# Weight-unpacking schedule of the NVFP4 feed-forward reworked into slot-counted steps, with buffer pools regrouped

A Trainium2 kernel in Tile, reviewed for correctness before it was run.

## The reference

~~~python
import numpy as np
import jax
import jax.numpy as jnp
def _softmax(x, axis=-1):
    return jax.nn.softmax(x, axis=axis)
def _gelu(x):
    return jax.nn.gelu(x, approximate=True)
def _silu(x):
    return jax.nn.silu(x)
def _sigmoid(x):
    return jax.nn.sigmoid(x)
def _layernorm(x, axis=-1, eps=1e-05):
    m = jnp.mean(x, axis=axis, keepdims=True)
    v = jnp.var(x, axis=axis, keepdims=True)
    return (x - m) / jnp.sqrt(v + eps)
def _scatter_add(tgt, idx, src, axis=0):
    return tgt.at[idx].add(src)
def _segment_sum(src, seg, n):
    return jax.ops.segment_sum(src, seg, n)
kernel_name = 'mk_seq_preln_d1_jaxref_r4_a655c6'
def setup_inputs(seed: int=0):
    np.random.seed(seed)
    _w = jnp.asarray
    def _L0_attn_setup():
        import jax, jax.numpy as jnp
        import numpy as np
        DIM = 512
        HEAD_DIM = 128
        NH = DIM // HEAD_DIM
        CHUNK = 128
        def _forward(x, Wq, bq, Wk, bk, Wv, bv, Wbeta, bbeta, Walpha, balpha):
            B, T, D = x.shape
            H, S, C = (NH, HEAD_DIM, CHUNK)
            q = (x @ Wq + bq).reshape(B, T, H, S)
            k = (x @ Wk + bk).reshape(B, T, H, S)
            v = (x @ Wv + bv).reshape(B, T, H, S)
            k = k / jnp.maximum(jnp.linalg.norm(k, axis=-1, keepdims=True), 1e-12)
            alpha_val = jax.nn.sigmoid(x @ Walpha + balpha).reshape(B, T, H, 1)
            beta = jax.nn.softplus(x @ Wbeta + bbeta).reshape(B, T, H, 1)
            pad = -T % C
            def padt(t):
                return jnp.pad(t, ((0, 0), (0, pad), (0, 0), (0, 0))) if pad else t
            qp, kp, vp = (padt(q), padt(k), padt(v))
            ap, bp = (padt(alpha_val), padt(beta))
            Tp = T + pad
            n = Tp // C
            def ch(t):
                return t.reshape(B, n, C, H, t.shape[-1]).transpose(0, 1, 3, 2, 4)
            qc, kc, vc, bc = (ch(qp), ch(kp), ch(vp), ch(bp))
            cla = jnp.cumsum(jnp.log(ch(ap) + 1e-06), axis=3)
            decay = jnp.exp(cla - jnp.swapaxes(cla, -1, -2))
            causal = jnp.tril(jnp.ones((C, C), dtype=bool))
            decay = jnp.where(causal, decay, 0.0)
            attn = jnp.einsum('bnhcd,bnhed->bnhce', qc, kc) * jnp.swapaxes(bc, -1, -2) * decay
            y_local = jnp.einsum('bnhce,bnhed->bnhcd', attn, vc)
            chunk_decay = jnp.exp(cla)
            cla_end = cla[:, :, :, -1:, :]
            total_decay = jnp.exp(cla_end)
            decay_to_end = jnp.exp(cla_end - cla)
            kw = kc * bc * decay_to_end
            delta = jnp.einsum('bnhcd,bnhce->bnhde', vc, kw)
            state0 = jnp.zeros((B, H, S, S), x.dtype)
            def step(state, inp):
                q_i, yloc_i, cd_i, td_i, d_i = inp
                y_glob = jnp.einsum('bhce,bhde->bhcd', q_i, state) * cd_i
                new_state = state * td_i + d_i
                return (new_state, y_glob + yloc_i)
            xs = (jnp.moveaxis(qc, 1, 0), jnp.moveaxis(y_local, 1, 0), jnp.moveaxis(chunk_decay, 1, 0), jnp.moveaxis(total_decay, 1, 0), jnp.moveaxis(delta, 1, 0))
            final_state, y_chunks = jax.lax.scan(step, state0, xs)
            y = jnp.moveaxis(y_chunks, 0, 1)
            y = y.transpose(0, 1, 3, 2, 4).reshape(B, Tp, D)[:, :T, :]
            surprise = jnp.linalg.norm(y_local, axis=-1).mean(axis=-1)
            surprise = surprise.reshape(B, -1, 1).mean(axis=1, keepdims=True)
            return (y, final_state, surprise, alpha_val)
        def _reference_tuple_inner(x, Wq, bq, Wk, bk, Wv, bv, Wbeta, bbeta, Walpha, balpha):
            return _forward(x, Wq, bq, Wk, bk, Wv, bv, Wbeta, bbeta, Walpha, balpha)
        key = jax.random.key(seed)
        ks = jax.random.split(key, 6)
        B, T = (2, 1024)
        s = 1.0 / np.sqrt(DIM)
        def lin(k, out_dim):
            k1, k2 = jax.random.split(k)
            W = jax.random.uniform(k1, (DIM, out_dim), minval=-s, maxval=s, dtype=jnp.float32)
            b = jax.random.uniform(k2, (out_dim,), minval=-s, maxval=s, dtype=jnp.float32)
            return (W, b)
        Wq, bq = lin(ks[0], NH * HEAD_DIM)
        Wk, bk = lin(ks[1], NH * HEAD_DIM)
        Wv, bv = lin(ks[2], NH * HEAD_DIM)
        Wbeta, bbeta = lin(ks[3], NH)
        Walpha, _ = lin(ks[4], NH)
        balpha = jnp.full((NH,), 2.0, dtype=jnp.float32)
        x = jax.random.normal(ks[5], (B, T, DIM), dtype=jnp.float32)
        return {'x': x, 'Wq': Wq, 'bq': bq, 'Wk': Wk, 'bk': bk, 'Wv': Wv, 'bv': bv, 'Wbeta': Wbeta, 'bbeta': bbeta, 'Walpha': Walpha, 'balpha': balpha}
    _L0_attn_in = _L0_attn_setup()
    def _L0_ffn_setup():
        import jax, jax.numpy as jnp
        import numpy as np
        BLOCK_SIZE = 32
        HIDDEN_SIZE = 512
        MLP_DIM = 4096
        NVFP4_LUT = jnp.array([0.0, 0.5, 1.0, 1.5, 2.0, 3.0, 4.0, 6.0, 0.0, -0.5, -1.0, -1.5, -2.0, -3.0, -4.0, -6.0], dtype=jnp.float32)
        def dequant_nvfp4(W_packed, scales, block=BLOCK_SIZE):
            N = W_packed.shape[0]
            low = W_packed & 15
            high = W_packed >> 4 & 15
            idx = jnp.stack([low, high], axis=-1).reshape(N, -1)
            vals = NVFP4_LUT[idx]
            K = vals.shape[1]
            vals = vals.reshape(N, K // block, block) * scales[:, :, None]
            return vals.reshape(N, K)
        key = jax.random.key(seed)
        ks = jax.random.split(key, 7)
        x = jax.random.normal(ks[0], (4, 32, HIDDEN_SIZE), dtype=jnp.float32)
        gate_W_packed = jax.random.randint(ks[1], (MLP_DIM, HIDDEN_SIZE // 2), 0, 64, dtype=jnp.int32)
        gate_scales = jax.random.uniform(ks[2], (MLP_DIM, HIDDEN_SIZE // BLOCK_SIZE), dtype=jnp.float32) * 0.1 + 0.001
        up_W_packed = jax.random.randint(ks[3], (MLP_DIM, HIDDEN_SIZE // 2), 0, 64, dtype=jnp.int32)
        up_scales = jax.random.uniform(ks[4], (MLP_DIM, HIDDEN_SIZE // BLOCK_SIZE), dtype=jnp.float32) * 0.1 + 0.001
        down_W_packed = jax.random.randint(ks[5], (HIDDEN_SIZE, MLP_DIM // 2), 0, 64, dtype=jnp.int32)
        down_scales = jax.random.uniform(ks[6], (HIDDEN_SIZE, MLP_DIM // BLOCK_SIZE), dtype=jnp.float32) * 0.1 + 0.001
        return {'x': x, 'gate_W_packed': gate_W_packed, 'gate_scales': gate_scales, 'up_W_packed': up_W_packed, 'up_scales': up_scales, 'down_W_packed': down_W_packed, 'down_scales': down_scales}
    _L0_ffn_in = _L0_ffn_setup()
    _d = {'L0_attn_x': _L0_attn_in['x'], 'L0_attn_Wq': _L0_attn_in['Wq'], 'L0_attn_bq': _L0_attn_in['bq'], 'L0_attn_Wk': _L0_attn_in['Wk'], 'L0_attn_bk': _L0_attn_in['bk'], 'L0_attn_Wv': _L0_attn_in['Wv'], 'L0_attn_bv': _L0_attn_in['bv'], 'L0_attn_Wbeta': _L0_attn_in['Wbeta'], 'L0_attn_bbeta': _L0_attn_in['bbeta'], 'L0_attn_Walpha': _L0_attn_in['Walpha'], 'L0_attn_balpha': _L0_attn_in['balpha'], 'L0_ffn_gate_W_packed': _L0_ffn_in['gate_W_packed'], 'L0_ffn_gate_scales': _L0_ffn_in['gate_scales'], 'L0_ffn_up_W_packed': _L0_ffn_in['up_W_packed'], 'L0_ffn_up_scales': _L0_ffn_in['up_scales'], 'L0_ffn_down_W_packed': _L0_ffn_in['down_W_packed'], 'L0_ffn_down_scales': _L0_ffn_in['down_scales']}
    _x0 = _d['L0_attn_x']
    _d['L0_attn_x'] = jax.random.normal(jax.random.fold_in(jax.random.key(seed), 1), (4, 512, 512), dtype=_x0.dtype)
    del _x0
    return _d
def reference(L0_attn_x, L0_attn_Wq, L0_attn_bq, L0_attn_Wk, L0_attn_bk, L0_attn_Wv, L0_attn_bv, L0_attn_Wbeta, L0_attn_bbeta, L0_attn_Walpha, L0_attn_balpha, L0_ffn_gate_W_packed, L0_ffn_gate_scales, L0_ffn_up_W_packed, L0_ffn_up_scales, L0_ffn_down_W_packed, L0_ffn_down_scales):
    def _L0_attn_ref(x, Wq, bq, Wk, bk, Wv, bv, Wbeta, bbeta, Walpha, balpha):
        import jax, jax.numpy as jnp
        import numpy as np
        DIM = 512
        HEAD_DIM = 128
        NH = DIM // HEAD_DIM
        CHUNK = 128
        def _forward(x, Wq, bq, Wk, bk, Wv, bv, Wbeta, bbeta, Walpha, balpha):
            B, T, D = x.shape
            H, S, C = (NH, HEAD_DIM, CHUNK)
            q = (x @ Wq + bq).reshape(B, T, H, S)
            k = (x @ Wk + bk).reshape(B, T, H, S)
            v = (x @ Wv + bv).reshape(B, T, H, S)
            k = k / jnp.maximum(jnp.linalg.norm(k, axis=-1, keepdims=True), 1e-12)
            alpha_val = jax.nn.sigmoid(x @ Walpha + balpha).reshape(B, T, H, 1)
            beta = jax.nn.softplus(x @ Wbeta + bbeta).reshape(B, T, H, 1)
            pad = -T % C
            def padt(t):
                return jnp.pad(t, ((0, 0), (0, pad), (0, 0), (0, 0))) if pad else t
            qp, kp, vp = (padt(q), padt(k), padt(v))
            ap, bp = (padt(alpha_val), padt(beta))
            Tp = T + pad
            n = Tp // C
            def ch(t):
                return t.reshape(B, n, C, H, t.shape[-1]).transpose(0, 1, 3, 2, 4)
            qc, kc, vc, bc = (ch(qp), ch(kp), ch(vp), ch(bp))
            cla = jnp.cumsum(jnp.log(ch(ap) + 1e-06), axis=3)
            decay = jnp.exp(cla - jnp.swapaxes(cla, -1, -2))
            causal = jnp.tril(jnp.ones((C, C), dtype=bool))
            decay = jnp.where(causal, decay, 0.0)
            attn = jnp.einsum('bnhcd,bnhed->bnhce', qc, kc) * jnp.swapaxes(bc, -1, -2) * decay
            y_local = jnp.einsum('bnhce,bnhed->bnhcd', attn, vc)
            chunk_decay = jnp.exp(cla)
            cla_end = cla[:, :, :, -1:, :]
            total_decay = jnp.exp(cla_end)
            decay_to_end = jnp.exp(cla_end - cla)
            kw = kc * bc * decay_to_end
            delta = jnp.einsum('bnhcd,bnhce->bnhde', vc, kw)
            state0 = jnp.zeros((B, H, S, S), x.dtype)
            def step(state, inp):
                q_i, yloc_i, cd_i, td_i, d_i = inp
                y_glob = jnp.einsum('bhce,bhde->bhcd', q_i, state) * cd_i
                new_state = state * td_i + d_i
                return (new_state, y_glob + yloc_i)
            xs = (jnp.moveaxis(qc, 1, 0), jnp.moveaxis(y_local, 1, 0), jnp.moveaxis(chunk_decay, 1, 0), jnp.moveaxis(total_decay, 1, 0), jnp.moveaxis(delta, 1, 0))
            final_state, y_chunks = jax.lax.scan(step, state0, xs)
            y = jnp.moveaxis(y_chunks, 0, 1)
            y = y.transpose(0, 1, 3, 2, 4).reshape(B, Tp, D)[:, :T, :]
            surprise = jnp.linalg.norm(y_local, axis=-1).mean(axis=-1)
            surprise = surprise.reshape(B, -1, 1).mean(axis=1, keepdims=True)
            return (y, final_state, surprise, alpha_val)
        def _reference_tuple_inner(x, Wq, bq, Wk, bk, Wv, bv, Wbeta, bbeta, Walpha, balpha):
            return _forward(x, Wq, bq, Wk, bk, Wv, bv, Wbeta, bbeta, Walpha, balpha)
        return _reference_tuple_inner(x, Wq, bq, Wk, bk, Wv, bv, Wbeta, bbeta, Walpha, balpha)[0]
    def _L0_ffn_ref(x, gate_W_packed, gate_scales, up_W_packed, up_scales, down_W_packed, down_scales):
        import jax, jax.numpy as jnp
        import numpy as np
        BLOCK_SIZE = 32
        HIDDEN_SIZE = 512
        MLP_DIM = 4096
        NVFP4_LUT = jnp.array([0.0, 0.5, 1.0, 1.5, 2.0, 3.0, 4.0, 6.0, 0.0, -0.5, -1.0, -1.5, -2.0, -3.0, -4.0, -6.0], dtype=jnp.float32)
        def dequant_nvfp4(W_packed, scales, block=BLOCK_SIZE):
            N = W_packed.shape[0]
            low = W_packed & 15
            high = W_packed >> 4 & 15
            idx = jnp.stack([low, high], axis=-1).reshape(N, -1)
            vals = NVFP4_LUT[idx]
            K = vals.shape[1]
            vals = vals.reshape(N, K // block, block) * scales[:, :, None]
            return vals.reshape(N, K)
        B, S, H = x.shape
        xt = x.reshape(B * S, H)
        Wg = dequant_nvfp4(gate_W_packed, gate_scales)
        Wu = dequant_nvfp4(up_W_packed, up_scales)
        Wd = dequant_nvfp4(down_W_packed, down_scales)
        gate = jnp.einsum('th,nh->tn', xt, Wg)
        up = jnp.einsum('th,nh->tn', xt, Wu)
        gelu = jnp.tanh(0.7978845608028654 * (gate + 0.044715 * gate ** 3)) * gate * 0.5 + gate * 0.5
        inter = gelu * up
        out = jnp.einsum('tn,hn->th', inter, Wd)
        return out.reshape(B, S, H)
    x = L0_attn_x
    x = x + _L0_attn_ref(_layernorm(x, axis=-1), L0_attn_Wq, L0_attn_bq, L0_attn_Wk, L0_attn_bk, L0_attn_Wv, L0_attn_bv, L0_attn_Wbeta, L0_attn_bbeta, L0_attn_Walpha, L0_attn_balpha)
    x = x + _L0_ffn_ref(_layernorm(x, axis=-1), L0_ffn_gate_W_packed, L0_ffn_gate_scales, L0_ffn_up_W_packed, L0_ffn_up_scales, L0_ffn_down_W_packed, L0_ffn_down_scales)
    return x
_drawn_inputs = setup_inputs
def setup_inputs(seed=0):
    import zlib
    import numpy as np
    out = dict(_drawn_inputs(seed))
    spreads = {'L0_attn_balpha': (2.0, 0.2)}
    factors = {'L0_attn_bbeta': 6.467}
    for name, (base, spread) in spreads.items():
        noise = np.random.default_rng([zlib.crc32(name.encode()), seed]).standard_normal(out[name].shape)
        drawn = base * np.exp(spread * noise) if base else spread * noise
        out[name] = jnp.asarray(drawn.astype(out[name].dtype))
    for name, factor in factors.items():
        out[name] = (out[name] * factor).astype(out[name].dtype)
    return out
~~~

## The kernel before

This version passed the check below.

~~~python
from contextlib import ExitStack
import concourse.bass as bass
import concourse.tile as tile
from concourse import mybir
from concourse.masks import make_identity
from concourse._compat import with_exitstack
F32 = mybir.dt.float32
F32R = mybir.dt.float32r
F16 = mybir.dt.float16
I32 = mybir.dt.int32
U16 = mybir.dt.uint16
AF = mybir.ActivationFunctionType
ALU = mybir.AluOpType
AX = mybir.AxisListType
PSUM = bass.MemoryType.PSUM
DRAM = bass.MemoryType.DRAM
SP = mybir.EngineType.SP
ACT = mybir.EngineType.Activation
P = 128
E12 = 2.0**-12
HI = 1.0 - 2.0**-13
ONE_E = 1.0 + E12
def f32(t):
    return t.bitcast(F32)
@with_exitstack
def tile_gated_linear_attention__then__nvfp4_geglu(
    ctx: ExitStack,
    tc: tile.TileContext,
    x: bass.AP,
    Wq: bass.AP,
    Wk: bass.AP,
    Wv: bass.AP,
    Wab: bass.AP,
    bqT: bass.AP,
    bk: bass.AP,
    bv: bass.AP,
    bab: bass.AP,
    gate_p: bass.AP,
    gate_s: bass.AP,
    up_p: bass.AP,
    up_s: bass.AP,
    down_p: bass.AP,
    down_s: bass.AP,
    out: bass.AP,
):
    nc = tc.nc
    B, T, D = x.shape
    H = D // P
    NCH = T // P
    NT = B * NCH
    KC = D // P
    MLP = gate_p.shape[1]
    MT = MLP // P
    MC = 4
    NH = NT * H
    xf = x.rearrange("b t d -> (b t) d")
    of = out.rearrange("b t d -> (b t) d")
    dram = ctx.enter_context(tc.tile_pool(name="dram", bufs=1, space=DRAM))
    h2d = [
        [dram.tile([KC, P, T], F32, tag=f"h2_{b}_{j}", name=f"h2_{b}_{j}") for j in range(3)]
        for b in range(B)
    ]
    accd = [dram.tile([P, D], F32, tag=f"acc_{t}", name=f"acc_{t}") for t in range(NT)]
    def pool(where, name, bufs, **kw):
        return where.enter_context(tc.tile_pool(name=name, bufs=bufs, reuse_waits="tile", **kw))
    const = pool(ctx, "const", 1)
    raw = pool(ctx, "raw", 2)
    deq = pool(ctx, "deq", 1)
    wgu_a = pool(ctx, "wgu_a", 1)
    wd_a = pool(ctx, "wd_a", 1)
    ident = const.tile([P, P], F32, tag="ident", name="ident")
    make_identity(nc, ident)
    tri = const.tile([P, P], F32, tag="tri", name="tri")
    nc.gpsimd.memset(tri, 1.0)
    nc.gpsimd.affine_select(
        out=tri, in_=tri, compare_op=ALU.is_ge, fill=0.0, base=0,
        pattern=[[1, P]], channel_multiplier=-1,
    )
    negm = const.tile([P, H, P], F32, tag="negm", name="negm")
    nc.gpsimd.memset(negm, 0.0)
    nc.gpsimd.affine_select(
        out=negm, in_=negm, compare_op=ALU.is_ge, fill=-30000.0, base=0,
        pattern=[[0, H], [1, P]], channel_multiplier=-1,
    )
    ones = const.tile([P, P], F32, tag="ones", name="ones")
    nc.gpsimd.memset(ones, 1.0)
    eps_ln = const.tile([P, 1], F32, tag="eps_ln", name="eps_ln")
    nc.gpsimd.memset(eps_ln, 1e-5)
    eps_la = const.tile([P, 1], F32, tag="eps_la", name="eps_la")
    nc.gpsimd.memset(eps_la, 1e-6)
    def dequant(pk, sc, n, w3, key):
        i32 = deq.tile([P, 2, n], I32, tag="i32", name=f"i32_{key}")
        w = deq.tile([P, 2, n], F32, tag="w", name=f"w_{key}")
        wh, wl, wm = w3
        def field(two, shift):
            nc.vector.tensor_scalar(
                i32[:, two, :], pk, shift, 3, ALU.logical_shift_left, ALU.arith_shift_right
            )
        def masked():
            nc.vector.tensor_scalar(i32, i32, -0x72000000, None, ALU.bitwise_and)
        def scaled():
            nc.vector.scalar_tensor_tensor(
                w, i32.bitcast(F16).rearrange("p two (n half) -> p two n half", half=2)[:, :, :, 1],
                16384.0 * 4096.0, sc.unsqueeze(1).to_broadcast([P, 2, n]),
                ALU.mult, ALU.mult,
            )
        return [
            (0.43, lambda: field(0, 28)),
            (0.43, lambda: field(1, 24)),
            (0.86, masked),
            (1.22, scaled),
            (None, lambda: nc.scalar.activation(wh, w, AF.Copy, scale=HI * E12)),
            (1.22, lambda: nc.vector.scalar_tensor_tensor(wl, f32(wh), -4096.0, w, ALU.mult, ALU.add)),
            (None, lambda: nc.gpsimd.tensor_tensor(wm, f32(wh), f32(wl), ALU.subtract)),
        ]
    wgu = {}
    wd = {}
    def gate_up_weights(mt, where):
        cols = slice(mt * P, (mt + 1) * P)
        pk = raw.tile([P, 4 * P], I32, tag="pk", name=f"pk_gu{mt}")
        sc = raw.tile([P, 4 * P], F32, tag="sc", name=f"sc_gu{mt}")
        for i, (pkd, scl) in enumerate(((gate_p, gate_s), (up_p, up_s))):
            nc.sync.dma_start(
                pk[:, i * 2 * P : (i + 1) * 2 * P].rearrange("p (c n) -> p c n", c=2),
                pkd[:, cols].rearrange("(c p) n -> p c n", p=P),
            )
            for c in range(2):
                nc.sync.dma_start(
                    sc[:, (2 * i + c) * P : (2 * i + c + 1) * P],
                    scl[c * 8 : (c + 1) * 8, cols].unsqueeze(1).to_broadcast([8, 16, P]),
                )
        def start():
            wgu[mt] = [where.tile([P, 2, 4 * P], F32R, tag=f"wgu{j}", name=f"wgu{mt}_{j}") for j in range(3)]
            return dequant(pk, sc, 4 * P, wgu[mt], f"gu{mt}")
        return start
    def down_weights(i, where):
        pk = raw.tile([P, D], I32, tag="pk", name=f"pk_d{i}")
        nc.sync.dma_start(pk, down_p[i * P : (i + 1) * P, :])
        sc = raw.tile([P, D], F32, tag="sc", name=f"sc_d{i}")
        nc.sync.dma_start(sc, down_s[i * 8 : (i + 1) * 8, :].unsqueeze(1).to_broadcast([8, 16, D]))
        def start():
            wd[i] = [where.tile([P, 2, D], F32R, tag=f"wd{j}", name=f"wd{i}_{j}") for j in range(3)]
            return dequant(pk, sc, D, wd[i], f"d{i}")
        return start
    with ExitStack() as actx:
        aw = pool(actx, "aw", 1)
        hTp = pool(actx, "hTp", 1)
        xin = pool(actx, "xin", 2 * NCH)
        a1 = pool(actx, "a1", 1)
        a2 = pool(actx, "a2", 2)
        ag = pool(actx, "ag", 1)
        small = pool(actx, "small", 4)
        pp_ = pool(actx, "proj", 2, space=PSUM)
        ps = pool(actx, "aps", 1, space=PSUM)
        def norm_stats(srcs, key):
            n = len(srcs)
            mv = small.tile([P, n, 2], F32, tag="mv", name=f"mv_{key}")
            for i, s in enumerate(srcs):
                st = small.tile([P, 6], F32, tag="st", name=f"st_{key}_{i}")
                nc.vector.bn_stats(st, s)
                nc.vector.bn_aggr(mv[:, i, :], st)
            sd = small.tile([P, n], F32, tag="sd", name=f"sd_{key}")
            nc.scalar.activation(sd, mv[:, :, 1], AF.Sqrt, bias=eps_ln)
            rs = small.tile([P, n], F32, tag="rs", name=f"rs_{key}")
            nc.vector.reciprocal(rs, sd)
            return mv, rs
        def norm_transposed(src, mean, rstd, key):
            hn = a2.tile([P, KC // 2, 2, P], F32, tag="hn", name=f"hn_{key}")
            nc.vector.tensor_scalar(
                hn, src.rearrange("p (c j two) -> p c two j", two=2, j=P),
                mean, rstd, ALU.subtract, ALU.mult,
            )
            tp = ps.tile([P, KC, P], F32, tag="tp", name=f"tp_{key}", bufs=2)
            for k in range(KC):
                nc.tensor.transpose(tp[:, k, :], hn[:, k // 2, k % 2, :], ident)
            return tp
        loads = []
        def load(b, nm):
            got = []
            for n in range(NCH):
                t = b * NCH + n
                xt = xin.tile([P, D], F32, tag="x", name=f"{nm}{t}")
                loads.append(nc.sync.dma_start(xt, xf[t * P : (t + 1) * P, :]).ins)
                got.append(xt)
            return got
        def weights(nm, src, width):
            wt = aw.tile([P, KC, width], F32, tag=f"w{nm}", name=f"w{nm}")
            nc.sync.dma_start(
                wt.rearrange("p (c two) n -> p c two n", two=2),
                src.rearrange("(c p two) n -> p c two n", p=P, two=2),
            )
            return wt
        wab = aw.tile([P, KC, 2 * H], F32, tag="wab", name="wab")
        bq_sb = ag.tile([P, H], F32, tag="bq", name="bq_sb")
        bk_sb = ag.tile([P, D], F32, tag="bk", name="bk_sb")
        bv_sb = ag.tile([P, D], F32, tag="bv", name="bv_sb")
        bab_sb = ag.tile([P, 2 * H], F32, tag="bab", name="bab_sb")
        with tc.manual_schedule(engines={SP, ACT}):
            nc.scalar.dma_start(
                wab.rearrange("p (c two) n -> p c two n", two=2),
                Wab.rearrange("(c p two) n -> p c two n", p=P, two=2),
            )
            nc.scalar.dma_start(bq_sb, bqT)
            nc.scalar.dma_start(bab_sb, bab.partition_broadcast(P))
            xs = {0: load(0, "x")}
            wq = weights("q", Wq, D)
            wk = weights("k", Wk, D)
            nc.sync.dma_start(bk_sb, bk.partition_broadcast(P))
            wv = weights("v", Wv, D)
            nc.sync.dma_start(bv_sb, bv.partition_broadcast(P))
            xs[1] = load(1, "x")
        hT = {}
        def first_norm(b, xs):
            ht = hTp.tile([P, KC, T], F32, tag=f"hT{b}", name=f"hT{b}")
            hT[b] = ht
            mv, rs = norm_stats(xs, f"a{b}")
            for n in range(NCH):
                tp = norm_transposed(xs[n], mv[:, n, 0:1], rs[:, n : n + 1], f"a{b}_{n}")
                nc.scalar.copy(ht[:, :, n * P : (n + 1) * P], tp)
        def gt(nm):
            return ag.tile([P, NH], F32, tag=nm, name=nm)
        def th(a):
            return a.rearrange("p (t h) -> p t h", h=H)
        def gates():
            zps = ps.tile([P, NT, 2 * H], F32, tag="misc", name="zps")
            for t in range(NT):
                b, n = divmod(t, NCH)
                for k in range(KC):
                    nc.tensor.matmul(
                        zps[:, t, :], hT[b][:, k, n * P : (n + 1) * P], wab[:, k, :],
                        start=(k == 0), stop=(k == KC - 1),
                    )
            za, zb = gt("za"), gt("zb")
            for z, o in ((za, 0), (zb, H)):
                nc.vector.tensor_tensor(
                    th(z), zps[:, :, o : o + H],
                    bab_sb[:, o : o + H].unsqueeze(1).to_broadcast([P, NT, H]), ALU.add,
                )
            ea = gt("ea")
            nc.vector.tensor_scalar(za, za, -80.0, None, ALU.max)
            nc.scalar.activation(ea, za, AF.Exp, scale=-1.0)
            az, u, w1, dd, eq, lw, beta = (
                gt("az"), gt("u"), gt("w1"), gt("dd"), gt("eq"), gt("lw"), gt("beta")
            )
            nc.vector.scalar_tensor_tensor(az, zb, -1.0, zb, ALU.mult, ALU.max)
            nc.scalar.activation(u, az, AF.Exp, scale=-1.0)
            nc.vector.tensor_scalar(ea, ea, 1.0, None, ALU.add)
            alpha = gt("alpha")
            nc.vector.reciprocal(alpha, ea)
            la = gt("la")
            nc.scalar.activation(la, alpha, AF.Ln, bias=eps_la)
            nc.vector.tensor_scalar(w1, u, 1.0, None, ALU.add)
            nc.scalar.activation(lw, w1, AF.Ln)
            nc.vector.tensor_scalar(dd, w1, -1.0, None, ALU.add)
            nc.vector.tensor_scalar(eq, dd, 0.0, None, ALU.is_equal)
            nc.vector.tensor_tensor(dd, dd, eq, ALU.add)
            nc.vector.reciprocal(dd, dd)
            nc.vector.tensor_tensor(lw, lw, dd, ALU.mult)
            nc.vector.tensor_tensor(lw, lw, eq, ALU.add)
            nc.vector.tensor_tensor(lw, lw, u, ALU.mult)
            nc.vector.scalar_tensor_tensor(beta, zb, 0.0, lw, ALU.max, ALU.add)
            cps = ps.tile([P, 2, NH], F32, tag="misc", name="cps")
            nc.tensor.matmul(cps[:, 0, :], tri, la, start=True, stop=True)
            nc.tensor.matmul(cps[:, 1, :], ones, la, start=True, stop=True)
            ncla, bdte, td = gt("ncla"), gt("bdte"), gt("td")
            nc.vector.tensor_scalar(ncla, cps[:, 0, :], -1.0, None, ALU.mult)
            nc.scalar.activation(td, cps[:, 1, :], AF.Exp)
            nc.vector.tensor_tensor(bdte, cps[:, 1, :], ncla, ALU.add)
            nc.scalar.activation(bdte, bdte, AF.Exp)
            nc.vector.tensor_tensor(bdte, bdte, beta, ALU.mult)
            return la, beta, ncla, bdte, td
        def hd(a):
            return a.rearrange("p (h d) -> p h d", d=P)
        def bc(a):
            return a.unsqueeze(2).to_broadcast([P, H, P])
        def projections(b):
            ht = hT[b]
            qT = a1.tile([P, H, T], F32, tag="qT", name=f"qT{b}")
            for h in range(H):
                pq = pp_.tile([P, T], F32, tag="proj", name=f"pq_{b}_{h}")
                for k in range(KC):
                    nc.tensor.matmul(
                        pq, wq[:, k, h * P : (h + 1) * P], ht[:, k, :], start=(k == 0), stop=(k == KC - 1)
                    )
                nc.scalar.activation(qT[:, h, :], pq, AF.Identity, bias=bq_sb[:, h : h + 1])
            ks, vs = [], []
            ss = small.tile([P, NCH * H], F32, tag="ss", name=f"ss{b}")
            for n in range(NCH):
                for nm, w, bias, got in (("k", wk, bk_sb, ks), ("v", wv, bv_sb, vs)):
                    pp = pp_.tile([P, D], F32, tag="proj", name=f"p{nm}_{b}_{n}")
                    for k in range(KC):
                        nc.tensor.matmul(
                            pp, ht[:, k, n * P : (n + 1) * P], w[:, k, :], start=(k == 0), stop=(k == KC - 1)
                        )
                    s = a1.tile([P, D], F32, tag=f"{nm}{n}", name=f"{nm}_{b}_{n}")
                    nc.vector.tensor_tensor(s, pp, bias, ALU.add)
                    got.append(s)
                sq = a1.tile([P, D], F32, tag="sq", name=f"sq_{b}_{n}")
                nc.scalar.activation(sq, ks[n], AF.Square)
                nc.vector.tensor_reduce(ss[:, n * H : (n + 1) * H], hd(sq), AX.X, ALU.add)
            rn = small.tile([P, NCH * H], F32, tag="rn", name=f"rn{b}")
            nc.vector.tensor_scalar(ss, ss, 1e-24, None, ALU.max)
            nc.scalar.activation(ss, ss, AF.Sqrt)
            nc.vector.reciprocal(rn, ss)
            return qT, ks, vs, rn
        def chunks(b, acc, qT, ks, vs, rn):
            cols = slice(b * NCH * H, (b + 1) * NCH * H)
            brn = small.tile([P, NCH * H], F32, tag="brn", name=f"brn{b}")
            nc.vector.tensor_tensor(brn, rn, beta[:, cols], ALU.mult)
            kwf = small.tile([P, NCH * H], F32, tag="kwf", name=f"kwf{b}")
            nc.vector.tensor_tensor(kwf, rn, bdte[:, cols], ALU.mult)
            state = None
            for n in range(NCH):
                t = b * NCH + n
                toks = slice(n * P, (n + 1) * P)
                gc = slice(t * H, (t + 1) * H)
                bcol = slice(n * H, (n + 1) * H)
                key = f"{b}_{n}"
                k_sb, v_sb = ks[n], vs[n]
                lt = a1.tile([P, H, P], F32, tag="lt", name=f"lt_{key}")
                nc.gpsimd.tensor_tensor(
                    lt, tri.unsqueeze(1).to_broadcast([P, H, P]), bc(la[:, gc]), ALU.mult
                )
                pc = ps.tile([P, H, P], F32, tag="pc", name=f"pc_{key}")
                nc.tensor.matmul(pc, ones, lt, start=True, stop=True)
                dm = a2.tile([P, H, P], F32, tag="dm", name=f"dm_{key}")
                nc.vector.tensor_tensor(dm, pc, negm, ALU.add)
                if state is not None:
                    cd = a1.tile([P, H, P], F32, tag="cd", name=f"cd_{key}")
                    nc.scalar.activation(cd, pc, AF.Exp)
                    qc = a1.tile([P, H, P], F32, tag="qc", name=f"qc_{key}")
                    nc.gpsimd.tensor_tensor(qc, qT[:, :, toks], cd, ALU.mult)
                for h in range(H):
                    nc.scalar.activation(
                        dm[:, h, :], dm[:, h, :], AF.Exp, bias=ncla[:, t * H + h : t * H + h + 1]
                    )
                kT = a2.tile([P, H, P], F32, tag="kT", name=f"kT_{key}")
                tp = ps.tile([P, H, P], F32, tag="tp", name=f"tpk_{key}", bufs=2)
                for h in range(H):
                    nc.tensor.transpose(tp[:, h, :], k_sb[:, h * P : (h + 1) * P], ident)
                nc.scalar.copy(kT, tp)
                sp = ps.tile([P, H, P], F32, tag="sp", name=f"sp_{key}")
                for h in range(H):
                    nc.tensor.matmul(sp[:, h, :], kT[:, h, :], qT[:, h, toks], start=True, stop=True)
                at = a2.tile([P, H, P], F32, tag="at", name=f"at_{key}")
                nc.vector.tensor_tensor(at, sp, dm, ALU.mult)
                vb = a2.tile([P, H, P], F32, tag="vb", name=f"vb_{key}")
                nc.gpsimd.tensor_tensor(vb, hd(v_sb), bc(brn[:, bcol]), ALU.mult)
                yp = ps.tile([P, H, P], F32, tag="yp", name=f"yp_{key}")
                for h in range(H):
                    nc.tensor.matmul(yp[:, h, :], at[:, h, :], vb[:, h, :], start=True, stop=(state is None))
                    if state is not None:
                        nc.tensor.matmul(yp[:, h, :], qc[:, h, :], state[:, h, :], start=False, stop=True)
                nc.vector.tensor_tensor(acc[n], acc[n], yp.rearrange("p h d -> p (h d)"), ALU.add)
                nc.sync.dma_start(accd[t], acc[n])
                if n + 1 < NCH:
                    kw = a1.tile([P, H, P], F32, tag="kw", name=f"kw_{key}")
                    nc.gpsimd.tensor_tensor(kw, hd(k_sb), bc(kwf[:, bcol]), ALU.mult)
                    dp = ps.tile([P, H, P], F32, tag="misc", name=f"dp_{key}")
                    for h in range(H):
                        nc.tensor.matmul(
                            dp[:, h, :], kw[:, h, :], v_sb[:, h * P : (h + 1) * P], start=True, stop=True
                        )
                    new = a2.tile([P, H, P], F32, tag="state", name=f"state_{key}")
                    if state is None:
                        nc.vector.tensor_copy(new, dp)
                    else:
                        nc.gpsimd.tensor_tensor(new, state, bc(td[:, gc]), ALU.mult)
                        nc.vector.tensor_tensor(new, new, dp, ALU.add)
                    state = new
        def second_norm(b, acc):
            mv, rs = norm_stats(acc, f"f{b}")
            for n in range(NCH):
                tp = norm_transposed(acc[n], mv[:, n, 0:1], rs[:, n : n + 1], f"f{b}_{n}")
                hi, lo, mi = (
                    a2.tile([P, KC, P], F32R, tag=f"g{j}", name=f"g{j}_{b}_{n}") for j in range(3)
                )
                nc.scalar.activation(hi, tp, AF.Copy, scale=HI)
                nc.vector.tensor_tensor(lo, tp, f32(hi), ALU.subtract)
                nc.vector.scalar_tensor_tensor(mi, f32(hi), ONE_E, tp, ALU.mult, ALU.subtract)
                for j, g in enumerate((hi, lo, mi)):
                    nc.sync.dma_start(
                        h2d[b][j][:, :, n * P : (n + 1) * P].rearrange("k p t -> p k t"), f32(g)
                    )
        first_norm(0, xs[0])
        ready = {0: projections(0)}
        for b in range(1, B):
            first_norm(b, xs[1] if b == 1 else load(b, "x"))
        la, beta, ncla, bdte, td = gates()
        for b in range(B):
            if b not in ready:
                ready[b] = projections(b)
            acc = load(b, "xr")
            chunks(b, acc, *ready[b])
            second_norm(b, acc)
            if b < 2:
                with tc.issue_after(loads[-1]):
                    start = down_weights(0, wd_a) if b else gate_up_weights(0, wgu_a)
                for _, step in start():
                    step()
    xp = pool(ctx, "xp", 18)
    act = pool(ctx, "act", 2)
    accp = pool(ctx, "accp", NCH)
    ip = pool(ctx, "ip", MC + 1)
    wd_b = pool(ctx, "wd_b", MC // 2)
    wgu_b = pool(ctx, "wgu_b", MC)
    fps = pool(ctx, "fps", 8, space=PSUM)
    units = []
    for nxt in range(1, MT):
        units.append((nxt, gate_up_weights, nxt, wgu_b if nxt % (MC + 1) else wgu_a))
        if nxt % 2 == 0:
            units.append((nxt, down_weights, nxt // 2, wd_b if nxt // 2 % 3 else wd_a))
    waiting = list(units)
    loaded = []
    todo = []
    budget = [0.0]
    def fetch():
        if waiting:
            nxt, make, *which = waiting.pop(0)
            loaded.append((nxt, make(*which)))
    def unpack(us, upto):
        budget[0] += us
        fresh = True
        while todo or (loaded and loaded[0][0] <= upto):
            if not todo:
                todo.extend(loaded.pop(0)[1]())
            cost = todo[0][0]
            if cost is None:
                if not fresh:
                    return
            elif cost > budget[0]:
                return
            else:
                budget[0] -= cost
                fresh = False
            todo.pop(0)[1]()
            if len(todo) == 2:
                fetch()
        budget[0] = 0.0
    def gate_up(mt, x3, share, upto, key):
        w3 = wgu[mt]
        def product(i):
            pa = fps.tile([P, T], F32, tag="p", name=f"pa_{i}_{key}")
            pb = fps.tile([P, T], F32, tag="p", name=f"pb_{i}_{key}")
            for o, js in ((pa, (0, 1)), (pb, (2,))):
                for j in js:
                    for k in range(KC):
                        c = 2 * i + k // 2
                        nc.tensor.matmul(
                            o, w3[j][:, k % 2, c * P : (c + 1) * P], x3[j * KC + k],
                            start=(j == js[0] and k == 0), stop=(j == js[-1] and k == KC - 1),
                        )
            t = act.tile([P, T], F32, tag=f"t{i}", name=f"t{i}_{key}")
            nc.scalar.activation(t, pb, AF.Copy, scale=-1.0 / ONE_E)
            nc.vector.tensor_tensor(t, pa, t, ALU.add)
            return t
        g = product(0)
        nc.scalar.activation(g, g, AF.Gelu_apprx_tanh, scale=ONE_E)
        unpack(0.9 * share, upto)
        u = product(1)
        nc.vector.scalar_tensor_tensor(u, g, ONE_E, u, ALU.mult, ALU.mult)
        ih, il, im = (ip.tile([P, T], F32R, tag=f"i{j}", name=f"i{j}_{key}") for j in range(3))
        nc.scalar.activation(ih, u, AF.Copy, scale=HI)
        unpack(0.9 * share, upto)
        nc.vector.tensor_tensor(il, u, f32(ih), ALU.subtract)
        nc.vector.scalar_tensor_tensor(im, f32(ih), ONE_E, u, ALU.mult, ALU.subtract)
        return ih, il, im
    def down(b, ms, inter, acc, dst, upto, key):
        pas = [fps.tile([P, D], F32, tag="p", name=f"p_d{i}_{key}") for i in range(2 * NCH)]
        L = len(ms)
        def sums(n, which):
            for i in which:
                for o, js in ((pas[2 * n], (0, 1)), (pas[2 * n + 1], (2,))):
                    for j in js:
                        nc.tensor.matmul(
                            o, inter[i][j][:, n * P : (n + 1) * P], wd[ms[i] // 2][j][:, ms[i] % 2, :],
                            start=(i == 0 and j == js[0]), stop=(i == L - 1 and j == js[-1]),
                        )
        for ns in (range(NCH - 1), [NCH - 1]):
            for i in range(L - 1):
                for n in ns:
                    sums(n, [i])
        for n in range(NCH):
            sums(n, [L - 1])
            a = acc[n]
            nc.vector.scalar_tensor_tensor(a, pas[2 * n], ONE_E, a, ALU.mult, ALU.add)
            nc.vector.tensor_tensor(a, a, pas[2 * n + 1], ALU.subtract)
            nc.sync.dma_start(dst[n], a)
            unpack(0.7, upto)
    def load_x(i, which):
        for j, k in which:
            t = xp.tile([P, T], F32R, tag="x", name=f"x_{i}_{j}_{k}")
            nc.sync.dma_start(f32(t), h2d[i % B][j][k])
            x3[i].append(t)
    rounds = list(range(1 - MC, MT))
    jk = [(j, k) for j in range(3) for k in range(KC)]
    x3 = [[] for _ in rounds]
    with tc.manual_schedule():
        fetch()
        load_x(0, jk)
        fetch()
        for i, r in enumerate(rounds):
            b = i % B
            ts = range(b * NCH, (b + 1) * NCH)
            ms = [m for m in range(r, r + MC) if 0 <= m < MT]
            acc = []
            for t in ts:
                a = accp.tile([P, D], F32, tag="acc", name=f"acc_{i}_{t}")
                nc.sync.dma_start(a, accd[t])
                acc.append(a)
            if i + 1 < len(rounds):
                load_x(i + 1, jk[:6])
            inter = []
            for q, mt in enumerate(ms):
                inter.append(gate_up(mt, x3[i], MC / len(ms), r + MC, f"{i}_{mt}"))
            if i + 1 < len(rounds):
                load_x(i + 1, jk[6:])
            last = i + B >= len(rounds)
            dst = [of[t * P : (t + 1) * P, :] if last else accd[t] for t in ts]
            down(b, ms, inter, acc, dst, r + MC, f"{i}")
def kernel(**inputs):
    import numpy as np
    import concourse.bacc as bacc
    from concourse.bass_utils import run_bass_kernel_spmd
    a = {n: np.asarray(v) for n, v in inputs.items()}
    at, ff = "L0_attn_", "L0_ffn_"
    x = a[at + "x"]
    D = x.shape[2]
    H = D // P
    def columns(w):
        n, k = w.shape
        return w.reshape(n // (2 * P), P, 2, k).transpose(3, 0, 2, 1).reshape(k, n)
    arrays = {
        "x": x,
        "Wq": a[at + "Wq"],
        "Wk": a[at + "Wk"],
        "Wv": a[at + "Wv"],
        "Wab": np.concatenate([a[at + "Walpha"], a[at + "Wbeta"]], axis=1),
        "bqT": a[at + "bq"].reshape(H, P).T,
        "bk": a[at + "bk"],
        "bv": a[at + "bv"],
        "bab": np.concatenate([a[at + "balpha"], a[at + "bbeta"]]),
        "gate_p": columns(a[ff + "gate_W_packed"]),
        "gate_s": columns(a[ff + "gate_scales"]),
        "up_p": columns(a[ff + "up_W_packed"]),
        "up_s": columns(a[ff + "up_scales"]),
        "down_p": a[ff + "down_W_packed"].T,
        "down_s": a[ff + "down_scales"].T,
    }
    arrays = {f"in_{n}": np.ascontiguousarray(v) for n, v in arrays.items()}
    nc = bacc.Bacc("TRN2", target_bir_lowering=False, num_devices=1)
    args = [
        nc.dram_tensor(n, v.shape, mybir.dt.from_np(v.dtype), kind="ExternalInput").ap()
        for n, v in arrays.items()
    ]
    args.append(nc.dram_tensor("out_0", x.shape, F32, kind="ExternalOutput").ap())
    with tile.TileContext(nc) as tc:
        tile_gated_linear_attention__then__nvfp4_geglu(tc, *args)
    r = run_bass_kernel_spmd(nc, [arrays], core_ids=[0])
    return r.results[0]["out_0"]
~~~

## The change

The change replaces the time-budget scheduler for weight dequantization with a queue of equal steps, a fixed number per call, so that unpacking interleaves evenly with the gate/up matmuls. The last subtraction moves from GpSimd to VectorE, and the rounding activation is issued at the start of the next call so that ScalarE takes it between its other work. A second gate/up weight block is prepared during attention, so `wgu_a` grows to two buffers and `wgu_b` shrinks to three. The `at` tile is folded into `dm` to make room, and the PSUM and `ip` pools are split to control placement.

~~~diff
--- before.py
+++ after.py
@@ -65,9 +65,9 @@
         return where.enter_context(tc.tile_pool(name=name, bufs=bufs, reuse_waits="tile", **kw))
     const = pool(ctx, "const", 1)
     raw = pool(ctx, "raw", 2)
     deq = pool(ctx, "deq", 1)
-    wgu_a = pool(ctx, "wgu_a", 1)
+    wgu_a = pool(ctx, "wgu_a", 2)
     wd_a = pool(ctx, "wd_a", 1)
     ident = const.tile([P, P], F32, tag="ident", name="ident")
     make_identity(nc, ident)
     tri = const.tile([P, P], F32, tag="tri", name="tri")
@@ -91,29 +91,27 @@
     def dequant(pk, sc, n, w3, key):
         i32 = deq.tile([P, 2, n], I32, tag="i32", name=f"i32_{key}")
         w = deq.tile([P, 2, n], F32, tag="w", name=f"w_{key}")
         wh, wl, wm = w3
-        def field(two, shift):
-            nc.vector.tensor_scalar(
-                i32[:, two, :], pk, shift, 3, ALU.logical_shift_left, ALU.arith_shift_right
-            )
+        def fields():
+            for two, shift in enumerate((28, 24)):
+                nc.vector.tensor_scalar(
+                    i32[:, two, :], pk, shift, 3, ALU.logical_shift_left, ALU.arith_shift_right
+                )
         def masked():
             nc.vector.tensor_scalar(i32, i32, -0x72000000, None, ALU.bitwise_and)
         def scaled():
             nc.vector.scalar_tensor_tensor(
                 w, i32.bitcast(F16).rearrange("p two (n half) -> p two n half", half=2)[:, :, :, 1],
-                16384.0 * 4096.0, sc.unsqueeze(1).to_broadcast([P, 2, n]),
-                ALU.mult, ALU.mult,
+                16384.0 * 4096.0, sc.unsqueeze(1).to_broadcast([P, 2, n]), ALU.mult, ALU.mult,
             )
-        return [
-            (0.43, lambda: field(0, 28)),
-            (0.43, lambda: field(1, 24)),
-            (0.86, masked),
-            (1.22, scaled),
-            (None, lambda: nc.scalar.activation(wh, w, AF.Copy, scale=HI * E12)),
-            (1.22, lambda: nc.vector.scalar_tensor_tensor(wl, f32(wh), -4096.0, w, ALU.mult, ALU.add)),
-            (None, lambda: nc.gpsimd.tensor_tensor(wm, f32(wh), f32(wl), ALU.subtract)),
-        ]
+        def hi():
+            nc.scalar.activation(wh, w, AF.Copy, scale=HI * E12)
+        def lo():
+            nc.vector.scalar_tensor_tensor(wl, f32(wh), -4096.0, w, ALU.mult, ALU.add)
+        def mi():
+            nc.vector.tensor_tensor(wm, f32(wh), f32(wl), ALU.subtract)
+        return fields, masked, scaled, hi, lo, mi
     wgu = {}
     wd = {}
     def gate_up_weights(mt, where):
         cols = slice(mt * P, (mt + 1) * P)
@@ -150,8 +148,10 @@
         a2 = pool(actx, "a2", 2)
         ag = pool(actx, "ag", 1)
         small = pool(actx, "small", 4)
         pp_ = pool(actx, "proj", 2, space=PSUM)
+        p_misc = pool(actx, "misc", 1, space=PSUM)
+        p_pc = pool(actx, "pc", 1, space=PSUM)
         ps = pool(actx, "aps", 1, space=PSUM)
         def norm_stats(srcs, key):
             n = len(srcs)
             mv = small.tile([P, n, 2], F32, tag="mv", name=f"mv_{key}")
@@ -221,9 +221,9 @@
             return ag.tile([P, NH], F32, tag=nm, name=nm)
         def th(a):
             return a.rearrange("p (t h) -> p t h", h=H)
         def gates():
-            zps = ps.tile([P, NT, 2 * H], F32, tag="misc", name="zps")
+            zps = p_misc.tile([P, NT, 2 * H], F32, tag="misc", name="zps")
             for t in range(NT):
                 b, n = divmod(t, NCH)
                 for k in range(KC):
                     nc.tensor.matmul(
@@ -258,9 +258,9 @@
             nc.vector.tensor_tensor(lw, lw, dd, ALU.mult)
             nc.vector.tensor_tensor(lw, lw, eq, ALU.add)
             nc.vector.tensor_tensor(lw, lw, u, ALU.mult)
             nc.vector.scalar_tensor_tensor(beta, zb, 0.0, lw, ALU.max, ALU.add)
-            cps = ps.tile([P, 2, NH], F32, tag="misc", name="cps")
+            cps = p_misc.tile([P, 2, NH], F32, tag="misc", name="cps")
             nc.tensor.matmul(cps[:, 0, :], tri, la, start=True, stop=True)
             nc.tensor.matmul(cps[:, 1, :], ones, la, start=True, stop=True)
             ncla, bdte, td = gt("ncla"), gt("bdte"), gt("td")
             nc.vector.tensor_scalar(ncla, cps[:, 0, :], -1.0, None, ALU.mult)
@@ -320,9 +320,9 @@
                 lt = a1.tile([P, H, P], F32, tag="lt", name=f"lt_{key}")
                 nc.gpsimd.tensor_tensor(
                     lt, tri.unsqueeze(1).to_broadcast([P, H, P]), bc(la[:, gc]), ALU.mult
                 )
-                pc = ps.tile([P, H, P], F32, tag="pc", name=f"pc_{key}")
+                pc = p_pc.tile([P, H, P], F32, tag="pc", name=f"pc_{key}")
                 nc.tensor.matmul(pc, ones, lt, start=True, stop=True)
                 dm = a2.tile([P, H, P], F32, tag="dm", name=f"dm_{key}")
                 nc.vector.tensor_tensor(dm, pc, negm, ALU.add)
                 if state is not None:
@@ -341,23 +341,22 @@
                 nc.scalar.copy(kT, tp)
                 sp = ps.tile([P, H, P], F32, tag="sp", name=f"sp_{key}")
                 for h in range(H):
                     nc.tensor.matmul(sp[:, h, :], kT[:, h, :], qT[:, h, toks], start=True, stop=True)
-                at = a2.tile([P, H, P], F32, tag="at", name=f"at_{key}")
-                nc.vector.tensor_tensor(at, sp, dm, ALU.mult)
+                nc.vector.tensor_tensor(dm, sp, dm, ALU.mult)
                 vb = a2.tile([P, H, P], F32, tag="vb", name=f"vb_{key}")
                 nc.gpsimd.tensor_tensor(vb, hd(v_sb), bc(brn[:, bcol]), ALU.mult)
                 yp = ps.tile([P, H, P], F32, tag="yp", name=f"yp_{key}")
                 for h in range(H):
-                    nc.tensor.matmul(yp[:, h, :], at[:, h, :], vb[:, h, :], start=True, stop=(state is None))
+                    nc.tensor.matmul(yp[:, h, :], dm[:, h, :], vb[:, h, :], start=True, stop=(state is None))
                     if state is not None:
                         nc.tensor.matmul(yp[:, h, :], qc[:, h, :], state[:, h, :], start=False, stop=True)
                 nc.vector.tensor_tensor(acc[n], acc[n], yp.rearrange("p h d -> p (h d)"), ALU.add)
                 nc.sync.dma_start(accd[t], acc[n])
                 if n + 1 < NCH:
                     kw = a1.tile([P, H, P], F32, tag="kw", name=f"kw_{key}")
                     nc.gpsimd.tensor_tensor(kw, hd(k_sb), bc(kwf[:, bcol]), ALU.mult)
-                    dp = ps.tile([P, H, P], F32, tag="misc", name=f"dp_{key}")
+                    dp = p_misc.tile([P, H, P], F32, tag="misc", name=f"dp_{key}")
                     for h in range(H):
                         nc.tensor.matmul(
                             dp[:, h, :], kw[:, h, :], v_sb[:, h * P : (h + 1) * P], start=True, stop=True
                         )
@@ -392,53 +391,56 @@
                 ready[b] = projections(b)
             acc = load(b, "xr")
             chunks(b, acc, *ready[b])
             second_norm(b, acc)
-            if b < 2:
+            if b < 3:
                 with tc.issue_after(loads[-1]):
-                    start = down_weights(0, wd_a) if b else gate_up_weights(0, wgu_a)
-                for _, step in start():
+                    start = down_weights(0, wd_a) if b == 1 else gate_up_weights(b // 2, wgu_a)
+                for step in start():
                     step()
     xp = pool(ctx, "xp", 18)
     act = pool(ctx, "act", 2)
+    ip_a = pool(ctx, "ip_a", 1)
     accp = pool(ctx, "accp", NCH)
-    ip = pool(ctx, "ip", MC + 1)
+    ip_b = pool(ctx, "ip_b", MC)
     wd_b = pool(ctx, "wd_b", MC // 2)
-    wgu_b = pool(ctx, "wgu_b", MC)
+    wgu_b = pool(ctx, "wgu_b", MC - 1)
     fps = pool(ctx, "fps", 8, space=PSUM)
     units = []
-    for nxt in range(1, MT):
-        units.append((nxt, gate_up_weights, nxt, wgu_b if nxt % (MC + 1) else wgu_a))
+    for nxt in range(2, MT):
+        units.append((nxt, gate_up_weights, nxt, wgu_a if nxt % (MC + 1) < 2 else wgu_b))
         if nxt % 2 == 0:
             units.append((nxt, down_weights, nxt // 2, wd_b if nxt // 2 % 3 else wd_a))
     waiting = list(units)
     loaded = []
-    todo = []
-    budget = [0.0]
+    queue = []
+    rounding = []
     def fetch():
         if waiting:
             nxt, make, *which = waiting.pop(0)
             loaded.append((nxt, make(*which)))
-    def unpack(us, upto):
-        budget[0] += us
-        fresh = True
-        while todo or (loaded and loaded[0][0] <= upto):
-            if not todo:
-                todo.extend(loaded.pop(0)[1]())
-            cost = todo[0][0]
-            if cost is None:
-                if not fresh:
-                    return
-            elif cost > budget[0]:
-                return
-            else:
-                budget[0] -= cost
-                fresh = False
-            todo.pop(0)[1]()
-            if len(todo) == 2:
-                fetch()
-        budget[0] = 0.0
-    def gate_up(mt, x3, share, upto, key):
+    def more():
+        if not loaded:
+            return
+        nxt, start = loaded.pop(0)
+        fields, masked, scaled, hi, lo, mi = start()
+        def third():
+            scaled()
+            rounding.append(hi)
+            fetch()
+        at = len(queue) - 2 if len(queue) > 2 else len(queue)
+        queue.insert(at, (nxt, fields))
+        queue.extend([(nxt, masked), (nxt, third), (nxt, lo), (nxt, mi)])
+    def unpack(slots, upto):
+        while rounding:
+            rounding.pop(0)()
+        for _ in range(slots):
+            if len(queue) <= 2:
+                more()
+            if queue and queue[0][0] <= upto:
+                queue.pop(0)[1]()
+    made = [-1]
+    def gate_up(mt, x3, slots, upto, key):
         w3 = wgu[mt]
         def product(i):
             pa = fps.tile([P, T], F32, tag="p", name=f"pa_{i}_{key}")
             pb = fps.tile([P, T], F32, tag="p", name=f"pb_{i}_{key}")
@@ -455,18 +457,20 @@
             nc.vector.tensor_tensor(t, pa, t, ALU.add)
             return t
         g = product(0)
         nc.scalar.activation(g, g, AF.Gelu_apprx_tanh, scale=ONE_E)
-        unpack(0.9 * share, upto)
+        unpack(slots, upto)
         u = product(1)
         nc.vector.scalar_tensor_tensor(u, g, ONE_E, u, ALU.mult, ALU.mult)
+        made[0] += 1
+        ip = ip_b if made[0] % (MC + 1) else ip_a
         ih, il, im = (ip.tile([P, T], F32R, tag=f"i{j}", name=f"i{j}_{key}") for j in range(3))
         nc.scalar.activation(ih, u, AF.Copy, scale=HI)
-        unpack(0.9 * share, upto)
+        unpack(slots, upto)
         nc.vector.tensor_tensor(il, u, f32(ih), ALU.subtract)
         nc.vector.scalar_tensor_tensor(im, f32(ih), ONE_E, u, ALU.mult, ALU.subtract)
         return ih, il, im
-    def down(b, ms, inter, acc, dst, upto, key):
+    def down(b, ms, inter, acc, dst, key):
         pas = [fps.tile([P, D], F32, tag="p", name=f"p_d{i}_{key}") for i in range(2 * NCH)]
         L = len(ms)
         def sums(n, which):
             for i in which:
@@ -485,9 +489,8 @@
             a = acc[n]
             nc.vector.scalar_tensor_tensor(a, pas[2 * n], ONE_E, a, ALU.mult, ALU.add)
             nc.vector.tensor_tensor(a, a, pas[2 * n + 1], ALU.subtract)
             nc.sync.dma_start(dst[n], a)
-            unpack(0.7, upto)
     def load_x(i, which):
         for j, k in which:
             t = xp.tile([P, T], F32R, tag="x", name=f"x_{i}_{j}_{k}")
             nc.sync.dma_start(f32(t), h2d[i % B][j][k])
@@ -511,14 +514,14 @@
             if i + 1 < len(rounds):
                 load_x(i + 1, jk[:6])
             inter = []
             for q, mt in enumerate(ms):
-                inter.append(gate_up(mt, x3[i], MC / len(ms), r + MC, f"{i}_{mt}"))
+                inter.append(gate_up(mt, x3[i], 1 + MC // (len(ms) + 1), r + MC, f"{i}_{mt}"))
             if i + 1 < len(rounds):
                 load_x(i + 1, jk[6:])
             last = i + B >= len(rounds)
             dst = [of[t * P : (t + 1) * P, :] if last else accd[t] for t in ts]
-            down(b, ms, inter, acc, dst, r + MC, f"{i}")
+            down(b, ms, inter, acc, dst, f"{i}")
 def kernel(**inputs):
     import numpy as np
     import concourse.bacc as bacc
     from concourse.bass_utils import run_bass_kernel_spmd
~~~

## The check

The check is the build for the chip, then a run in the instruction-level simulator with its race detector on. The run must end, and the outputs must be finite and agree with the reference within bounds. The ways it can end:

A. it passes
B. a data race: two accesses to the same memory (SBUF, PSUM or DRAM) that nothing orders, a PSUM bank conflict among them
C. a semaphore race: a wait that different increments can meet, or an increment or clear that is not ordered with a wait and can change what the wait sees
D. deadlock or hang: instructions wait on each other for ever, whether the build finds the cycle, the simulator stops, or the run times out
E. NaN or inf turns up in an output or on the way
F. wrong values: finite, but they differ from the reference by more than the check allows
G. a read of memory that was never written or still holds another tile's data, or an access out of bounds
H. the build refuses the kernel: no space, an operand or instruction that the hardware rules do not allow, or a check of the builder such as low-precision accumulation
I. the chip stops the program with an error

## The review, before the run

**Least trusted: the order of `hi` and `lo`.** `lo` reads `f32(wh)`, and only `hi` writes `wh`. The queue holds `fields, masked, third, lo, mi`. `hi` is not in it: `third` does `rounding.append(hi)`, and `rounding` is emptied only at the top of the next `unpack`. The order is right only if `third` is the last step of its call. That holds for `slots == 1`, but the caller passes `1 + MC // (len(ms) + 1)`: 3, 2, 2, 1 for 1, 2, 3, 4 blocks.

Trace from the start:
- Two `fetch()` calls give `loaded = [gu2, d1]`.
- Round 0 has r=-3, `ms=[0]`, upto 1. `more()` queues gu2's five steps with nxt=2. Since 2 > 1, nothing runs.
- Round 1 has r=-2, `ms=[0, 1]`, upto 2, slots 2. In `gate_up(0)` the first `unpack` runs `fields`, `masked`.
- The second `unpack` runs `third`, which calls `scaled` and parks `hi`. The queue is now `[lo, mi]`, so `more()` is called.
- In `more()`, `at = len(queue) - 2 if len(queue) > 2 else len(queue)` gives 2. `more()` is only ever called with length at most 2, so the new `fields` never goes ahead of `lo`.
- The second slot pops `lo` of gu2, and its `hi` comes only at the next `unpack`.

So `scalar_tensor_tensor(wl, f32(wh), -4096.0, w, ...)` precedes every write of `wh` for block 2. The FFN is under `tc.manual_schedule()`, which keeps each engine's instructions in the order written, and dependency tracking cannot invent a producer that is traced later. Block 3 repeats it in round 2: d1's `lo, mi`, then `fields, masked`, then `third, lo` in one call. The old `unpack` prevented this by returning at a `None` cost when `fresh` was false.

`wh` of block 2 is a first-use tile of `wgu_b`. That pool spans about 165440 to 202304 bytes per partition, over the attention pools `a2` and `ag`. The read therefore meets an earlier tile's bytes or a tile with no slot yet. The simulator refuses such a read. A build-time complaint, or a stuck slot allocation, is the alternative.

**Checked and found safe**
- SBUF, attention phase: 56896 global plus 150976 is 207872 bytes per partition. The Trainium skill's SBUF page gives about 208 KiB (212992) usable. The FFN phase stays at 202304, as before.
- PSUM: proj 2, misc 1, pc 1, then tp 2, sp 1, yp 1 make 8 banks. `fps` takes 8 after these close.
- Gate/up slots: `nxt % (MC + 1) < 2` sends 0, 1, 5, 6, 10, 11 and so on to two buffers and the rest to three. Block m always follows m-5, whose last reader is in round m-5. Its writes start no earlier than round m-4 (`r + MC`). No slot cycle.
- Down slots: three deep; block i follows i-3, last read in round 2i-5, written from round 2i-4.
- `raw`: `fetch()` runs after `scaled`, when `pk` and `sc` of that unit have been read; two buffers suffice.
- `ip_a`/`ip_b`: `made` rotates over five sets, and a round uses at most four.
- Throughput: steady state needs 7.5 steps per round and gets 8. d1 and d2 finish before the `down` that reads them.
- Attention-phase dequant: `for step in start(): step()` runs all six steps in the right order, `hi` before `lo`.
- `dm` written in place: same shape and index pattern, one PSUM input, and the matmuls read it afterwards.
- `mi` on VectorE: same operands and arithmetic, no PSUM operand.
- `fetch`/`more` at the end of the list: both guard against empty lists.

The steady state is sound. The fault lies in the ramp-up rounds, where a call has more than one slot.

A 0.03, B 0.03, C 0.01, D 0.08, E 0.04, F 0.04, G 0.65, H 0.11, I 0.01

Forecast: G.

## The result

The version read memory that it had not written, or went out of bounds.

~~~text
RuntimeError: Attempt to read data for sbuf tensor wgu2_0_2165 (id: 435) accessed memory that's potentially conflicting with
  - qc_3_3_1941 (line 331, id: 382)
  - hn_f3_2_2022 (line 168, id: 400)
  - hn_f3_3_2038 (line 168, id: 404)
~~~

## The repair

A later version passed the same check. Against the failing version:

~~~diff
--- before.py
+++ after.py
@@ -427,9 +427,13 @@
             scaled()
             rounding.append(hi)
             fetch()
+        def fourth():
+            while rounding:
+                rounding.pop(0)()
+            lo()
         at = len(queue) - 2 if len(queue) > 2 else len(queue)
         queue.insert(at, (nxt, fields))
-        queue.extend([(nxt, masked), (nxt, third), (nxt, lo), (nxt, mi)])
+        queue.extend([(nxt, masked), (nxt, third), (nxt, fourth), (nxt, mi)])
     def unpack(slots, upto):
         while rounding:
             rounding.pop(0)()
~~~

## Why

**The fault.** `lo` computes `wl` from `f32(wh)`, and only `hi` writes `wh`. The changed code queues the steps `(nxt, fields)`, `(nxt, masked), (nxt, third), (nxt, lo), (nxt, mi)`. `hi` is not among them. `third` runs `rounding.append(hi)`, and `rounding` is drained only at the top of `unpack`. So `hi` comes before `lo` only if the call that runs `third` ends there. The caller passes `1 + MC // (len(ms) + 1)` slots, which is 3, 2, 2 and 1 for one, two, three and four blocks, so a call may run several steps.

**The order of events.**
- Before round 0, two `fetch()` calls put block 2 of gate/up and block 1 of down into `loaded`.
- Round 0 has `r = -3`, `ms = [0]`, `upto = 1`. `more()` queues block 2 with `nxt = 2`, and nothing is popped.
- Round 1 has `r = -2`, `ms = [0, 1]`, `upto = 2` and two slots. The first `unpack` in `gate_up` runs `fields` and `masked`.
- The second `unpack` runs `third` in its first slot, which parks `hi` and leaves `lo, mi`. The second slot calls `more()`, which inserts at index 2, behind both. It then pops `lo`.
- `hi` of block 2 runs at the next `unpack`, one call too late.

The first access to `wgu2_0`, which is `wh` of block 2, is therefore a read. All of this is traced under `tc.manual_schedule()`.

**The named tiles.** `2 % (MC + 1)` is 2, so block 2 comes from `wgu_b`. If pools stack in the order of the code, the persistent pools take 56896 bytes per partition, and `xp` through `wd_b` end at 165440. `wgu2_0` then covers 165440 to 169536.

In the attention phase `a1` ends at 165568, with `qc` as its last tag. `hn` is the first tag of `a2`, with two buffers from 165568 to 169664. The message lists `qc_3_3`, `hn_f3_2` and `hn_f3_3`: the last `qc` tile and the last two `hn` tiles. Nothing had written those bytes for block 2 before `lo` read them.

**The version before.** `hi` stood in the list between `scaled` and `lo` with cost `None`. `unpack` took the steps from the front of that one list, so `lo` could not overtake it; the return at `None` when `fresh` was false only put `hi` off to a later call, with `lo` still behind it.

**The repair.** The new `fourth` drains `rounding` and then calls `lo()`. The queue now holds `(nxt, fourth)` in place of `(nxt, lo)`. If the slot after `third` lies in the same call, `hi` is issued there; if a new call has begun, its top has already drained `rounding`. Either way `hi` precedes `lo`.

This is a cure and not a silencing, because the missing write now comes first and `wl` gets the intended operand. Every line of the repair belongs to it. The pool sizes, the PSUM pools, `dm` written in place and `mi` on VectorE are unchanged, and the repaired version passed with them.

**Not settled.** By the same trace, block 3 repeats the fault in round 2, but the message names only the first read. The output does not say whether the refusal came in the build or in the simulated run.

## On a chip

By the code, yes, though this was not run: nothing holds `lo` back for a write that is issued later, so it would read attention data left in those bytes. `wl` would become `w - 4096*g` for a leftover `g`, and `wh` plus `wl`/4096 would give about twice the weight minus `g`. Block 2 serves every batch, so the outputs of every batch would be affected, and nothing in the code would report it.

## The review in hindsight

The review named both the cause and the outcome. The deciding step was to count slots in a ramp-up round instead of in the steady state: "The second slot pops `lo` of gu2, and its `hi` comes only at the next `unpack`." That follows from two slots at `ms=[0, 1]`, and from `more()` inserting behind `lo` when the queue is two long.

Two details were inexact. The review credited the old order to the return at a `None` cost, but the list itself kept `hi` ahead of `lo`. It also put the pool "over the attention pools `a2` and `ag`", but the message also names `qc`, which is an `a1` tile. The review's own start address, 165440, lies 128 bytes below the end of `a1` at 165568. Summing `a1` as well would have shown it. Neither affected the forecast.

## What to carry to other kernels

When one step of a chain is moved out of an ordered queue into a side list, check that every consumer still comes after it for every number of steps that a call may take. Trace the ramp-up trips, where counts such as `1 + MC // (len(ms) + 1)` exceed one, because a steady state of one step per call hides the fault. Keeping the order inside the consumer, as `fourth` does, makes it independent of the slot count.
